# Transformer layer with token attention, state mixing and routed expert feed-forward

A Trainium2 kernel in raw Bass, and a series of changes to it. Each change is traced through the code, then its result is given.

The kernel runs four stages one after another, each with one program per engine, and orders the engines by hand-placed semaphores. `stage_qkv` loops over 8 batches, multiplies `xt` by `wqkv` into PSUM, cuts q and k into three BF16 parts and stores the parts and a ones-extended v in DRAM. `stage_attention` works through 4 units of 4 heads per batch: scores by query give the row maxima, scores by key are exponentiated into `probs`, and `add_pv` sums the weighted v and the row sum in the PSUM tensor `pv`. `copy_pv`, `turn_heads` and `normalise` then turn that sum and divide by the row sum. `stage_mix` and `stage_experts` follow, while SBUF such as `wg_e`, `wu_e` and `wd_e` is lent to the earlier stages through views like `q_rows`, `probs` and `v_unit`.

## The inputs

The reference program's inputs, by name, type and shape:

~~~text
x: float32 [8, 1, 512, 256]
cls_tok: float32 [1, 1, 256]
L0_tok_w_qkv: float32 [768, 256]
L0_tok_b_qkv: float32 [768]
L0_tok_w_out: float32 [256, 256]
L0_tok_b_out: float32 [256]
L0_attn_a_params: float32 [128]
L0_attn_B_w: float32 [256, 256]
L0_attn_C_w: float32 [256, 256]
L0_attn_D: float32 [256]
L0_ffn_Wg_s: float32 [512, 256]
L0_ffn_Wu_s: float32 [512, 256]
L0_ffn_Wd_s: float32 [256, 512]
L0_ffn_Wg: float32 [8, 512, 256]
L0_ffn_Wu: float32 [8, 512, 256]
L0_ffn_Wd: float32 [8, 256, 512]
L0_ffn_Wr: float32 [8, 256]
L0_ffn_rb: float32 [8]
~~~

## The kernel

This version passes the check below. Parts that the changes do not touch are left out, as marked.

~~~python
from contextlib import ExitStack
import numpy as np
import concourse.bass as bass
from concourse import mybir
FP32 = mybir.dt.float32
BF16 = mybir.dt.bfloat16
I32 = mybir.dt.int32
U32 = mybir.dt.uint32
ALU = mybir.AluOpType
ACT = mybir.ActivationFunctionType
AX = mybir.AxisListType
P = 128
B, S, D = 8, 512, 256
DC = D // P
TT = S // P
H, HD = 16, 16
G = 4
NG = H // G
PARTS = 3
Q_PART = (0, 0, 0, 1, 1, 2)
K_PART = (0, 1, 2, 0, 1, 0)
KROWS = HD * len(Q_PART)
SROWS = KROWS + PARTS
VW = 2 * HD
E = 8
F = 512
FC = F // P
T1 = S + 1
ROWS = B * T1
CAP = (ROWS + P - 1) // P
RING = 8
TILES = -(-((2 * ROWS + E * (P - 1)) // P) // RING) * RING
SPARE = TILES - 2 * ROWS // P
SLOTS = (E * CAP + SPARE) * P
EPS = 1e-5
def short(ap):
    return ap.bitcast(mybir.dt.float32r)
# ... lines 38 to 41 left out
def places(nc, ctx):
    def sb(name, shape, dtype):
        return ctx.enter_context(nc.sbuf_tensor(name, shape, dtype))
    def pb(name, shape, dtype):
        return ctx.enter_context(nc.psum_tensor(name, shape, dtype))
    def sem(name):
        return ctx.enter_context(nc.semaphore(name))
    return sb, pb, sem
def chain(eng, sem, start):
    count = [0]
    def link(instruction, wait=True):
        count[0] += 1
        instruction.then_inc(sem, 1)
        if wait:
            eng.wait_ge(sem, start + count[0])
    return link
def stage_qkv(nc, mem, dram):
    wqkv, bqk, bv = mem["wqkv"], mem["bqk"], mem["bv"]
    with ExitStack() as ctx:
        sb, pb, sem = places(nc, ctx)
        xt = mem["wu_e"][:, 0:2, :, :]
        qk_full, qk_rest = (mem["wu_e"][:, n:n + 2, :, :].rearrange("p e c n -> p (e c) n") for n in (2, 4))
        qk_parts = sb("qk_parts", [P, 4, PARTS, S], BF16)
        v_ones = sb("v_ones", [P, TT, H, VW], FP32)
        qk_ps = pb("qk_ps", [P, 4, S], FP32)
        v_ps = pb("v_ps", [P, 2, 2, D], FP32)
        fold_ps = pb("fold_ps", [P, 2, S], FP32)
        b_w, c_T = mem["mix_ud"][:, 0:2, :], mem["mix_ud"][:, 2:4, :]
        to_planes, from_planes = mem["mix_u"][:, 0:2, :], mem["mix_u"][:, 2:4, :]
        a_col = sb("a_col", [P, 1], FP32)
        sine = sb("sine", [P, P], FP32)
        before_f = sb("before_f", [P, P], FP32)
        lam = sb("lam", [P, 4], FP32)
        weights_in = sem("weights_in")
        x_in = [sem(f"x_in{n}") for n in range(2)]
        x_used = [sem(f"x_used{n}") for n in range(2)]
        qk_out = [sem(f"qk_out{n}") for n in range(4)]
        cut = [sem(f"cut{n}") for n in range(4)]
        parts_stored = [sem(f"parts_stored{n}") for n in range(4)]
        qk_made = sem("qk_made")
        v_half_made = sem("v_half_made")
        cut_step = sem("cut_step")
        v_step = sem("v_step")
        v_stored = sem("v_stored")
        ones_set = sem("ones_set")
        later_in = sem("later_in")
        omega_made = sem("omega_made")
        folded = sem("folded")
        lam_step = sem("lam_step")
        filled = sem("filled")
        block = ctx.enter_context(nc.Block())
        later_loads = mem["later_loads"] + [
            (a_col[:, :], dram["a_params"]), (sine[:, :], dram["sine"]), (b_w[:, :, :], dram["b_w"]),
            (c_T[:, :, :], dram["c_T"]), (to_planes[:, :, :], dram["to_planes"]),
            (from_planes[:, :, :], dram["from_planes"]), (before_f[:, :], dram["before"])]
        @block.gpsimd
        def _(pool):
            pool.memset(v_ones[:, :, :, :], 1.0).then_inc(ones_set, 1)
            with pool.Fori(0, B // 2) as i:
                for par in range(2):
                    pool.wait_ge(x_used[par], i)
                    pool.wait_ge(ones_set, 1)
                    pool.dma_start(xt[:, par, :, :], dram["xT"][bass.ds(2 * i + par, 1), :, :, :]
                                   .rearrange("b c p t -> p (b c) t")).then_inc(x_in[par], 16)
            pool.memset(mem["max_parts"][:, :, :], 0.0).then_inc(ones_set, 1)
            pool.wait_ge(ones_set, 2)
            pool.memset(mem["k_rows"][KROWS:SROWS, :, :, :], 1.0)
        @block.sync
        def _(sp):
            for dst, src in mem["first_loads"]:
                sp.dma_start(dst, src).then_inc(weights_in, 16)
            for dst, src in later_loads:
                sp.dma_start(dst, src).then_inc(later_in, 16)
            sp.dma_start(dram["table"][0:SLOTS, :].rearrange("(p n) c -> p (n c)", p=P),
                         dram["table_init"].rearrange("(p n) c -> p (n c)", p=P)).then_inc(filled, 16)
            sp.wait_ge(lam_step, 1)
            sp.dma_start(dram["x_rows"][ROWS:ROWS + P, :], mem["zeros"][:, :]).then_inc(filled, 16)
            sp.dma_start(dram["out"][ROWS:ROWS + P, :], mem["zeros"][:, :]).then_inc(filled, 16)
            def store(b):
                for j in range(4):
                    sp.wait_ge(cut[j], b + 1)
                    sp.dma_start(
                        dram["qk"][bass.ds(b, 1), j // 2, :, (j % 2) * P:(j % 2 + 1) * P, :]
                        .rearrange("b s p n -> p (b s) n"), qk_parts[:, j, :, :]).then_inc(parts_stored[j], 16)
                sp.wait_ge(v_step, TT * b + TT)
                sp.dma_start(dram["v"][bass.ds(b, 1), :, :].rearrange("b p n -> p (b n)"),
                             v_ones[:, :, :, :].rearrange("p t h w -> p (t h w)")).then_inc(v_stored, 16)
            with sp.Fori(0, B - 2) as b:
                store(b)
            for j in range(4):
                sp.wait_ge(parts_stored[j], 16)
            sp.wait_ge(v_stored, 16)
            load_unit(sp, mem, dram, 0, 0)
            store(B - 2)
            store(B - 1)
            for j in range(4):
                sp.wait_ge(parts_stored[j], 16 * B)
            sp.wait_ge(v_stored, 16 * B)
            sp.wait_ge(filled, 16 * 3)
        @block.tensor
        def _(pe):
            pe.wait_ge(weights_in, 16 * len(mem["first_loads"]))
            with pe.Fori(0, B // 2) as i:
                for par in range(2):
                    b = 2 * i + par
                    pe.wait_ge(x_in[par], 16 * i + 16)
                    for j in range(4):
                        pe.wait_ge(qk_out[j], b)
                        for c in range(DC):
                            mm = pe.matmul(qk_ps[:, j, :], wqkv[:, c, j * P:(j + 1) * P], xt[:, par, c, :],
                                           start=(c == 0), stop=(c == DC - 1))
                        mm.then_inc(qk_made, 1)
                    pe.wait_ge(v_step, TT * b)
                    for t in range(TT):
                        for c in range(DC):
                            mm = pe.matmul(v_ps[:, t // 2, t % 2, :], xt[:, par, c, t * P:(t + 1) * P],
                                           wqkv[:, c, 2 * D:3 * D], start=(c == 0), stop=(c == DC - 1))
                        if t == 1:
                            mm.then_inc(v_half_made, 1)
                    mm.then_inc(x_used[par], 1)
            pe.wait_ge(later_in, 16 * len(later_loads))
            for m in range(2):
                for c in range(2):
                    mm = pe.matmul(fold_ps[:, 0, m * D:(m + 1) * D], b_w[:, c, m * P:(m + 1) * P], to_planes[:, c, :],
                                   start=(c == 0), stop=(c == 1))
            mm.then_inc(folded, 1)
            for m in range(2):
                for c in range(2):
                    mm = pe.matmul(fold_ps[:, 1, m * D:(m + 1) * D], from_planes[:, c, m * P:(m + 1) * P], c_T[:, c, :],
                                   start=(c == 0), stop=(c == 1))
            mm.then_inc(folded, 1)
            pe.wait_ge(qk_out[0], B)
            pe.matmul(qk_ps[:, 0, 0:1], sine[:, :], a_col[:, :], start=True, stop=True).then_inc(omega_made, 1)
        @block.scalar
        def _(act):
            act.wait_ge(weights_in, 16 * len(mem["first_loads"]))
            with act.Fori(0, B) as b:
                for j in range(4):
                    act.wait_ge(cut[j], b)
                    act.wait_ge(qk_made, 4 * b + j + 1)
                    act.activation(qk_full[:, j, :], qk_ps[:, j, :], ACT.Identity,
                                   bias=bqk[:, j:j + 1]).then_inc(qk_out[j], 1)
            act.wait_ge(later_in, 16 * len(later_loads))
            act.activation(mem["identb"][:, :], mem["ident"][:, :], ACT.Copy)
            act.activation(mem["before"][:, :], before_f[:, :], ACT.Copy)
            for n, name in enumerate(("m1_T", "m2_T")):
                act.wait_ge(folded, n + 1)
                act.activation(mem[name][:, :, :], fold_ps[:, n, :].rearrange("p (m n) -> p m n", m=2), ACT.Copy)
        @block.vector
        def _(dve):
            dve.memset(mem["zeros"][:, :], 0.0)
            dve.memset(mem["minus_half"][:, :], -0.5)
            dve.memset(mem["all_ones"][:, :], 1.0)
            dve.memset(mem["ones_e"][:, :], 1.0)
            dve.memset(mem["cos"][:, 0:1], 1.0)
            dve.memset(mem["sin"][:, 0:1], 0.0).then_inc(lam_step, 1)
            dve.wait_ge(weights_in, 16 * len(mem["first_loads"]))
            dve.wait_ge(ones_set, 1)
            with dve.Fori(0, B // 2) as i:
                for par in range(2):
                    b = 2 * i + par
                    for j in range(4):
                        full, rest, parts = qk_full[:, j, :], qk_rest[:, j, :], qk_parts[:, j, :, :]
                        n = 12 * b + 3 * j
                        dve.wait_ge(parts_stored[j], 16 * b)
                        dve.wait_ge(qk_out[j], b + 1)
                        dve.tensor_copy(parts[:, 0, :], full).then_inc(cut_step, 1)
                        dve.wait_ge(cut_step, n + 1)
                        dve.tensor_tensor(rest, full, parts[:, 0, :], ALU.subtract).then_inc(cut_step, 1)
                        dve.wait_ge(cut_step, n + 2)
                        dve.tensor_copy(parts[:, 1, :], rest).then_inc(cut_step, 1)
                        dve.wait_ge(cut_step, n + 3)
                        dve.tensor_tensor(parts[:, 2, :], rest, parts[:, 1, :], ALU.subtract).then_inc(cut[j], 1)
                    dve.wait_ge(v_stored, 16 * b)
                    for t in range(TT):
                        if t < 2:
                            dve.wait_ge(v_half_made, b + 1)
                        else:
                            dve.wait_ge(x_used[par], i + 1)
                        dve.tensor_tensor(v_ones[:, t, :, 0:HD],
                                          v_ps[:, t // 2, t % 2, :].rearrange("p (h d) -> p h d", h=H),
                                          bv[:, :].rearrange("p (h d) -> p h d", h=H), ALU.add).then_inc(v_step, 1)
            w, w2, den, num = (lam[:, n:n + 1] for n in range(4))
            power = mem["power"]
            link = chain(dve, lam_step, 1)
            dve.wait_ge(omega_made, 1)
            link(dve.tensor_copy(w, qk_ps[:, 0, 0:1]))
            link(dve.tensor_tensor(w2, w, w, ALU.mult))
            link(dve.tensor_scalar(den, w2, 1.0, None, ALU.add))
            link(dve.reciprocal(den, den))
            link(dve.tensor_scalar(num, w2, -1.0, 1.0, ALU.mult, ALU.add))
            link(dve.tensor_tensor(power[:, 0, 0:1], num, den, ALU.mult))
            link(dve.tensor_scalar(w, w, -2.0, None, ALU.mult))
            link(dve.tensor_tensor(power[:, 0, 1:2], w, den, ALU.mult))
LOADS = 2 * len(Q_PART) + 1
def load_unit(sp, mem, dram, b, g, v_used=None):
    q_rows, k_rows, v_unit, done = mem["q_rows"], mem["k_rows"], mem["v_unit"], mem["unit_in"][g]
    for which, rows, order in ((0, q_rows, Q_PART), (1, k_rows, K_PART)):
        for n, s in enumerate(order):
            sp.dma_start(rows[HD * n:HD * (n + 1), g, :, :],
                         dram["qk"][bass.ds(b, 1), which, s, G * HD * g:G * HD * (g + 1), :]
                         .rearrange("b (h d) n -> d (b h) n", h=G)).then_inc(done, 16)
    if v_used is not None:
        sp.wait_ge(v_used, b)
    sp.dma_start(v_unit[:, g, :, :, :].rearrange("p t h w -> p t (h w)"),
                 dram["v"][bass.ds(b, 1), :, :].rearrange("b p (t n) -> p (b t) n", t=TT)
                 [:, :, G * VW * g:G * VW * (g + 1)]).then_inc(done, 16)
def raise_powers(pool, link, mem, scratch, k):
    cos, sin, power = mem["cos"], mem["sin"], mem["power"]
# ... lines 251 to 253 left out
    for to, part, by in ((0, cos, pc), (1, sin, ps), (2, cos, ps), (3, sin, pc)):
        link(pool.tensor_tensor(scratch[:, to, 0:m], part[:, 0:m], by.to_broadcast([P, m]), ALU.mult))
    link(pool.tensor_tensor(cos[:, n:n + m], scratch[:, 0, 0:m], scratch[:, 1, 0:m], ALU.subtract))
    link(pool.tensor_tensor(sin[:, n:n + m], scratch[:, 2, 0:m], scratch[:, 3, 0:m], ALU.add))
    if n < S:
        link(pool.tensor_tensor(scratch[:, 4, 0:2], power[:, k, :], power[:, k, :], ALU.mult))
        link(pool.tensor_tensor(power[:, k + 1, 0:1], scratch[:, 4, 0:1], scratch[:, 4, 1:2], ALU.subtract))
        link(pool.tensor_tensor(scratch[:, 4, 2:3], pc, ps, ALU.mult))
        link(pool.tensor_tensor(power[:, k + 1, 1:2], scratch[:, 4, 2:3], scratch[:, 4, 2:3], ALU.add))
def stage_attention(nc, mem, dram):
    ident, identb = mem["ident"], mem["identb"]
    with ExitStack() as ctx:
        sb, pb, sem = places(nc, ctx)
        q_rows, k_rows, v_unit, unit_in = (mem[n] for n in ("q_rows", "k_rows", "v_unit", "unit_in"))
        max_parts = mem["max_parts"]
        probs = mem["probs"]
# ... lines 270 to 277 left out
        by_key = pb("by_key", [P, 2, S], FP32)
        pv = pb("pv", [P, S], FP32)
        turned = pb("turned", [P, S], FP32)
        unit_used = [sem(f"unit_used{n}") for n in range(NG)]
# ... lines 282 to 285 left out
        query_scored = sem("query_scored")
        max_taken = sem("max_taken")
        max_split = sem("max_split")
        max_turned = sem("max_turned")
        max_copied = sem("max_copied")
        key_scored = sem("key_scored")
        pv_copied = sem("pv_copied")
        heads_turned = sem("heads_turned")
        sum_inv = sem("sum_inv")
        heads_done = sem("heads_done")
        heads_stored = mem["heads_stored"]
        first_in = sem("first_in")
        block = ctx.enter_context(nc.Block())
        turned_max = turned[:, 0:P // 2].bitcast(BF16)
        LAST = B - 1
        @block.gpsimd
        def _(pool):
            def split_max(b, g):
                u, rows = NG * b + g, neg_max[:, g % 2, :]
                pool.wait_ge(max_taken, G * TT // 2 * (u + 1))
                pool.wait_ge(max_turned, u)
                pool.sem_inc(split_step)
                pool.tensor_copy(max_parts[:, 0, :], rows).then_inc(max_split, 1)
                pool.wait_ge(max_split, 4 * u + 1)
                pool.tensor_tensor(neg_rest[:, :], rows, max_parts[:, 0, :], ALU.subtract).then_inc(max_split, 1)
                pool.wait_ge(max_split, 4 * u + 2)
                pool.sem_inc(split_step)
                pool.tensor_copy(max_parts[:, 1, :], neg_rest[:, :]).then_inc(max_split, 1)
                pool.wait_ge(max_split, 4 * u + 3)
                pool.tensor_tensor(max_parts[:, 2, :], neg_rest[:, :], max_parts[:, 1, :],
                                   ALU.subtract).then_inc(max_split, 1)
            def place_max(b, g):
                pool.wait_ge(max_copied, NG * b + g + 1)
# ... lines 319 to 336 left out
            for g in range(NG):
# ... lines 338 to 340 left out
                for k in ((4, 5), (6, 7), (8,), (9,))[g]:
                    raise_powers(pool, link, mem, turned_by, k)
            with pool.Fori(1, LAST) as b:
                batch(b)
            batch(LAST)
        @block.sync
        def _(sp):
            def reload_unit(b, g):
                sp.wait_ge(key_scored, G * TT * (NG * b + g - NG + 1))
                load_unit(sp, mem, dram, b, g, unit_used[g])
            def store_heads(b):
                sp.wait_ge(heads_done, NG * b + NG)
                sp.dma_start(dram["heads"][bass.ds(b, 1), :, :].rearrange("b p n -> p (b n)"),
                             heads[:, :, :].rearrange("p t n -> p (t n)")).then_inc(heads_stored, 16)
            for g in range(1, NG):
                load_unit(sp, mem, dram, 0, g)
            with sp.Fori(1, B) as b:
                for g in range(NG):
                    reload_unit(b, g)
                store_heads(b - 1)
            sp.dma_start(mem["heads_in"][:, :, :].rearrange("p t n -> p (t n)"), dram["heads"][0, :, :]).then_inc(first_in, 16)
            sp.wait_ge(first_in, 16)
            store_heads(LAST)
        def before(b, g):
            return (b, g - 1) if g else (b - 1, NG - 1)
        def key_tile(j):
            return j // 8 * 2 + j % 2
        LATE_PV = {3: 2, 7: 3}
        EARLY_PV = {11: 0, 15: 1}
        QUERIES = (1, 2, 1, 0)
        @block.tensor
        def _(pe):
# ... lines 373 to 380 left out
            def score_by_key(b, g, j):
                kt, h = key_tile(j), j // 2 % G
                pe.wait_ge(exp_done[j % 2], G * TT // 2 * (NG * b + g) + j // 2)
                pe.matmul(by_key[:, j % 2, :], k_rows[0:SROWS, g, h, kt * P:(kt + 1) * P],
                          q_rows[0:SROWS, g, h, :], start=True, stop=True).then_inc(key_scored, 1)
            def add_pv(b, g, kt):
                u = NG * b + g
                if kt == 0:
                    pe.wait_ge(pv_copied, u)
                if kt % 2 == 0:
                    for buf in range(2):
                        pe.wait_ge(exp_done[buf], G * TT // 2 * u + G + 2 * kt)
                for h in range(G):
                    mm = pe.matmul(pv[VW * h:VW * (h + 1), :], v_unit[:, g, kt, h, :],
                                   probs[:, G * (kt // 2) + h, kt % 2, :], start=(kt == 0), stop=(kt == TT - 1))
                if kt == TT - 1:
                    mm.then_inc(unit_used[g], 1)
            def turn_max(b, g):
                u = NG * b + g
                pe.wait_ge(max_split, 4 * u + 4)
                if not (isinstance(u, int) and u < 3):
                    pe.wait_ge(heads_done, u - 2)
                pe.transpose(turned_max, max_parts[:, :, :].rearrange("p s n -> p (s n)"),
                             identb[:, :]).then_inc(max_turned, 1)
            def turn_heads(b, g, maxima):
                pe.wait_ge(pv_copied, NG * b + g + 1)
# ... lines 407 to 432 left out
                    if j == 9 and prev:
                        turn_heads(bp, gp, next_max)
                    if j in LATE_PV and prev:
                        add_pv(bp, gp, LATE_PV[j])
                    if j in EARLY_PV:
                        add_pv(b, g, EARLY_PV[j])
            for g in range(2):
                pe.wait_ge(unit_in[g], 16 * LOADS)
                for k in range(G * TT):
                    score_by_query(0, g, k)
                    if g == 1 and k == 3:
                        turn_max(0, 0)
            for g in range(NG):
                unit(0, g)
            with pe.Fori(1, LAST) as b:
                for g in range(NG):
                    unit(b, g)
            for g in range(NG):
                unit(LAST, g)
            for kt in LATE_PV.values():
                add_pv(LAST, NG - 1, kt)
            turn_heads(LAST, NG - 1, False)
        @block.vector
        def _(dve):
            def take_max(b, g, n):
                u = NG * b + g
                if n == 0 and not (isinstance(u, int) and u < 2):
                    dve.wait_ge(max_split, 4 * (u - 1))
                dve.wait_ge(query_scored, u * G * TT + 2 * n + 2)
                dve.tensor_reduce(neg_max[:, g % 2, 2 * n:2 * n + 2], by_query[:, 2 * (n % 2):2 * (n % 2) + 2, :], AX.X,
                                  ALU.max, negate=True).then_inc(max_taken, 1)
            def normalise(b, g):
                u = NG * b + g
                cols = turned[:, :].rearrange("p (t h w) -> p t h w", t=TT, h=G)
                dve.wait_ge(heads_turned, u + 1)
                dve.reciprocal(row_sum[:, :, :], cols[:, :, :, HD]).then_inc(sum_inv, 1)
                dve.wait_ge(sum_inv, u + 1)
                if g == 0:
                    dve.wait_ge(heads_stored, 16 * b)
                dve.tensor_tensor(heads[:, :, G * HD * g:G * HD * (g + 1)].rearrange("p t (h w) -> p t h w", h=G),
                                  cols[:, :, :, 0:HD],
                                  row_sum[:, :, :].unsqueeze(3).to_broadcast([P, TT, G, HD]),
                                  ALU.mult).then_inc(heads_done, 1)
            def unit(b, g):
                b2, g2 = b + (g + 2) // NG, (g + 2) % NG
                ahead = not (isinstance(b2, int) and b2 > LAST)
                prev = not (isinstance(b, int) and b == 0 and g == 0)
                for n in range(G * TT // 2):
                    if ahead:
                        take_max(b2, g2, n)
                    if n == 5 and prev:
                        normalise(*before(b, g))
            for g in range(2):
                for n in range(G * TT // 2):
                    take_max(0, g, n)
            for g in range(NG):
                unit(0, g)
            with dve.Fori(1, LAST) as b:
                for g in range(NG):
                    unit(b, g)
            for g in range(NG):
                unit(LAST, g)
            normalise(LAST, NG - 1)
        @block.scalar
        def _(act):
            def copy_max(b, g):
                u = NG * b + g
                act.wait_ge(max_turned, u + 1)
                if not (isinstance(u, int) and u < 1):
                    bp, gp = before(b, g)
                    act.wait_ge(max_in[gp], 16 * bp + 16)
                act.activation(max_rows[:, :], turned_max[0:PARTS * G * TT, :], ACT.Copy).then_inc(max_copied, 1)
            def exponentials(b, g, j):
                act.wait_ge(key_scored, G * TT * (NG * b + g) + j + 1)
                act.activation(probs[:, key_tile(j) // 2 * G + j // 2 % G, j % 2, :], by_key[:, j % 2, :], ACT.Exp,
                               scale=float(HD) ** -0.5).then_inc(exp_done[j % 2], 1)
            def copy_pv(b, g):
                act.wait_ge(unit_used[g], b + 1)
                act.wait_ge(heads_turned, NG * b + g)
                act.activation(heads_T[:, :], pv[:, :], ACT.Copy).then_inc(pv_copied, 1)
            def unit(b, g):
                b1, g1 = b + (g + 1) // NG, (g + 1) % NG
                for j in range(G * TT):
                    exponentials(b, g, j)
                    if j == 1 and not (isinstance(b1, int) and b1 > LAST):
                        copy_max(b1, g1)
                    if j == 7 and not (isinstance(b, int) and b == 0 and g == 0):
                        copy_pv(*before(b, g))
            copy_max(0, 0)
            for g in range(NG):
                unit(0, g)
            with act.Fori(1, LAST) as b:
                for g in range(NG):
                    unit(b, g)
            for g in range(NG):
                unit(LAST, g)
            copy_pv(LAST, NG - 1)
# ... lines 530 to 543 left out
TOP_STEPS = 14
# ... lines 545 to 551 left out
SLOT_STEPS = 8
POOL_CUTS = ((0, 1, 2), (11, 14))
DVE_CUTS = ((3, 4), (5, 6, 7, 8, 9, 10, 12, 13, 15))
def shorten_weights(act, mem, n):
    w, part = (mem[("wg_" if n < E else "wu_") + name] for name in ("e", "short"))
    act.activation(short(part[:, n % E, :, :]), w[:, n % E, :, :], ACT.Copy).then_inc(mem["ev_cut"]["shortened"], 1)
def cut_weights(eng, mem, n):
    w, part, rest = (mem[("wg_" if n < E else "wu_") + name] for name in ("e", "short", "rest"))
    eng.wait_ge(mem["ev_cut"]["shortened"], n + 1)
    return eng.tensor_tensor(short(rest[:, n % E, :, :]), w[:, n % E, :, :], part[:, n % E, :, :], ALU.subtract)
def stage_mix(nc, mem, dram):
    ident = mem["ident"]
    with ExitStack() as ctx:
# ... lines 565 to 614 left out
        def _(sp):
            def step(b, par, prev, this, nxt):
                if nxt:
                    sp.wait_ge(mem["heads_stored"], 16 * B)
                    sp.wait_ge(ev["heads_turned"], b + 1)
                    sp.dma_start(heads[:, :, :].rearrange("p t n -> p (t n)"),
                                 dram["heads"][bass.ds(b + 1, 1), :, :].rearrange("b p n -> p (b n)")
                                 ).then_inc(ev["heads_in"], 16)
                if not prev:
                    for name, rows, done in (("x_rows", cls_u2, "cls_h2"), ("out", cls_h, "cls_done")):
                        sp.wait_ge(ev[done], 2 if name == "x_rows" else 1)
                        sp.dma_start(dram[name][0:ROWS, :].rearrange("(b t) n -> b t n", t=T1)[:, 0, :],
                                     rows[0:B, :]).then_inc(ev["cls_stored"], 16)
                if this:
                    for name in ("wg_e", "wu_e", "wd_e"):
                        sp.dma_start(mem[name][:, bass.ds(b, 1), :, :], dram[name][:, bass.ds(b, 1), :, :]
                                     ).then_inc(mem["experts_in"], 16)
                    sp.wait_ge(ev["u2_done"], b + 1)
                    sp.dma_start(dram["x_rows"][bass.ds(T1 * b + 1, S), :].rearrange("(t p) n -> p t n", p=P),
                                 u[:, :, :]).then_inc(ev["u2_stored"], 16)
                if prev:
                    sp.wait_ge(ev["acc_done"], 2 * b)
                    sp.dma_start(out_rows[bass.ds(T1 * b - T1 + 1, S), :].rearrange("(t p) n -> p t n", p=P),
                                 h2[:, 1 - par, :, :]).then_inc(ev["acc_stored"], 16)
            batches(sp, step)
            sp.wait_ge(ev["u2_stored"], 16 * B)
# ... lines 641 to 688 left out
        def _(act):
# ... lines 690 to 693 left out
            def copy_turned(to, b, turned, copied):
                act.wait_ge(ev[turned], b + 1)
                act.activation(to[:, :, :], turn[:, :, :], ACT.Copy).then_inc(ev[copied], 1)
            def class_copy(n, to, bank):
                act.wait_ge(ev["cls_turned"], n + 1)
                act.activation(to, cls_ps[bank][:, 0:D].rearrange("p (c n) -> p c n", c=2), ACT.Copy).then_inc(ev["cls_copied"], 1)
            def step(b, par, prev, this, nxt):
                if this:
# ... lines 702 to 874 left out
        def _(dve):
# ... lines 876 to 898 left out
            def normalise(b, rows, which):
                dve.wait_ge(ev[f"pow{which}"], b + 1)
                for t in range(TT):
                    last = dve.tensor_scalar(u[:, t, :], rows[:, t, :], mv[:, t, 0:1], rstd[:, t:t + 1],
                                             ALU.subtract, ALU.mult)
                last.then_inc(ev["u_done" if which == 1 else "u2_done"], 1)
# ... lines 905 to 921 left out
            def step(b, par, prev, this, nxt):
# ... lines 923 to 944 left out
                if this:
# ... lines 946 to 949 left out
                    dve.wait_ge(ev["y_made"], 2 * b)
                    scan(dve.tensor_tensor(hidden[:, 0, :], back[:, 0, :], back[:, 1, :], ALU.subtract), wait=False)
                    dve.tensor_tensor(hidden[:, 1, :], back[:, 2, :], back[:, 3, :], ALU.add).then_inc(ev["state_done"], 1)
                if not prev:
# ... lines 954 to 989 left out
            def class_norm(n, to, done):
# ... lines 991 to 993 left out
                dve.wait_ge(ev["cls_pow"], n + 1)
                dve.tensor_scalar(to, cls_h, cls_mv[:, n, 0:1], cls_rstd[:, n:n + 1], ALU.subtract, ALU.mult).then_inc(ev[done], 1)
            def class_mix():
                class_norm(0, cls_u, "cls_u")
# ... lines 998 to 1054 left out
def stage_experts(nc, mem, dram):
    ident = mem["ident"]
    R = RING
    X = 4
    with ExitStack() as ctx:
# ... lines 1060 to 1082 left out
        LOOPS = TILES // R
        @block.sync
        def _(sp):
            def load_slot(i, r):
                q = sp.value_load(tile_i[0:1, 0, bass.ds(R * i + r, 1)], min_val=0, max_val=SLOTS // P - 1)
                sp.dma_start(slot[:, r, :], dram["table"][bass.ds(q * P, P), :]).then_inc(slot_in[r], 16)
            for r in range(R):
                load_slot(0, r)
            with sp.Fori(0, LOOPS - 1) as i:
                for r in range(R):
                    sp.wait_ge(y_added, 16 * (R * i + r + 1))
                    load_slot(i + 1, r)
            sp.wait_ge(y_added, 16 * TILES)
        @block.gpsimd
        def _(pool):
            def gather(i, r):
                pool.wait_ge(slot_in[r % R], 16 * (i + r // R) + 16)
                if not (isinstance(i, int) and i == 0 and r < X):
                    pool.wait_ge(ev["x_turned"], R * i + r - X + 1)
                pool.sem_inc(ev["dma_begun"])
                pool.indirect_dma_start(
                    out=x_in[:, r % X, :], out_offset=None, in_=dram["x_rows"],
                    in_offset=bass.IndirectOffsetOnAxis(ap=slot[:, r % R, 0:1].bitcast(U32), axis=0)
                ).then_inc(x_gathered[r % X], 16)
            def add(i, r):
                pool.wait_ge(ev["y_done"], R * i + r + 1)
                pool.wait_ge(y_added, 16 * (R * i + r))
                pool.sem_inc(ev["dma_begun"])
                pool.indirect_dma_start(
                    out=dram["out"], in_=y[:, r % 2, :], in_offset=None, compute_op=ALU.add,
                    out_offset=bass.IndirectOffsetOnAxis(ap=slot[:, r, 0:1].bitcast(U32), axis=0)
                ).then_inc(y_added, 16)
            pool.wait_ge(mem["acc_stored"], 16 * B)
            for r in range(X):
                gather(0, r)
            for n in POOL_CUTS[1]:
                cut_weights(pool, mem, n).then_inc(mem["ev_cut"]["pool"], 1)
                pool.wait_ge(mem["ev_cut"]["pool"], len(POOL_CUTS[0]) + POOL_CUTS[1].index(n) + 1)
            with pool.Fori(0, LOOPS - 1) as i:
                for r in range(R):
                    add(i, r)
                    gather(i, r + X)
            for r in range(R):
                add(LOOPS - 1, r)
                if r < R - X:
                    gather(LOOPS - 1, r + X)
# ... lines 1129 to 1187 left out
        def _(act):
            def silu(t, par):
                act.wait_ge(ev["gate_made"], t + 1)
                if not (isinstance(t, int) and t == 0):
                    act.wait_ge(ev["acts_done"], t - 1)
                act.activation(gate[:, par, :], ps_up[:, par, 0, :], ACT.Silu).then_inc(ev["silu"], 1)
            def body(i, last):
                for r in range(R):
                    t, par = R * i + r, r % 2
                    if not (last and r == R - 1):
                        silu(t + 1, 1 - par)
                    act.wait_ge(ev["acts_turned"], t + 1)
                    act.wait_ge(ev["down_made"], t)
                    act.activation(acts_T[:, :, :], ps_a[:, :].rearrange("p (m n) -> p m n", m=FC),
                                   ACT.Copy).then_inc(ev["aT_copied"], 1)
            for n in range(E, 2 * E):
                if n == 2 * E - 1:
                    act.wait_ge(mem["acc_stored"], 16 * B)
                shorten_weights(act, mem, n)
            silu(0, 0)
            with act.Fori(0, LOOPS - 1) as i:
                body(i, False)
            body(LOOPS - 1, True)
        @block.vector
        def _(dve):
            def copy_x(t, par):
                dve.wait_ge(ev["x_turned"], t + 1)
                if not (isinstance(t, int) and t < 2):
                    dve.wait_ge(ev["up_made"], t - 1)
                turned = ps_x[:, 0:D].rearrange("p (c n) -> p c n", c=DC)
                dve.tensor_copy(short(x_T[:, par, :, :]), turned).then_inc(ev["xT_copied"], 1)
                dve.wait_ge(ev["xT_copied"], t + 1)
                dve.tensor_tensor(short(x_rest[:, par, :, :]), turned, x_T[:, par, :, :], ALU.subtract).then_inc(ev["x_cut"], 1)
            def act(t, par):
                dve.wait_ge(ev["silu"], t + 1)
                dve.wait_ge(ev["up_made"], t + 1)
                if not (isinstance(t, int) and t == 0):
                    dve.wait_ge(ev["acts_turned"], t - 1)
                dve.tensor_tensor(acts[:, par, :], gate[:, par, :], ps_up[:, par, 1, :], ALU.mult).then_inc(ev["acts_done"], 1)
            def weigh(i, r):
                dve.wait_ge(ev["down_made"], R * i + r + 1)
                if not (isinstance(i, int) and i == 0 and r < 2):
                    dve.wait_ge(y_added, 16 * (R * i + r - 1))
                dve.tensor_scalar(y[:, r % 2, :], ps_y[:, r % 2, 0:D], slot[:, r, 1:2].bitcast(FP32), None,
                                  ALU.mult).then_inc(ev["y_done"], 1)
            def body(i, last):
                for r in range(R):
                    t, par = R * i + r, r % 2
                    if not (last and r >= R - 2):
                        copy_x(t + 2, par)
                    if not (last and r == R - 1):
                        act(t + 1, 1 - par)
                    weigh(i, r)
            for n in DVE_CUTS[1]:
                cut_weights(dve, mem, n).then_inc(mem["ev_cut"]["dve"], 1)
            copy_x(0, 0)
            copy_x(1, 1)
            act(0, 0)
            body(0, False)
            with dve.Fori(1, LOOPS - 1) as i:
                body(i, False)
            body(LOOPS - 1, True)
INPUTS = ("x", "cls_tok", "L0_tok_w_qkv", "L0_tok_b_qkv", "L0_tok_w_out", "L0_tok_b_out", "L0_attn_a_params",
          "L0_attn_B_w", "L0_attn_C_w", "L0_attn_D", "L0_ffn_Wg_s", "L0_ffn_Wu_s", "L0_ffn_Wd_s", "L0_ffn_Wg",
          "L0_ffn_Wu", "L0_ffn_Wd", "L0_ffn_Wr", "L0_ffn_rb")
def laid_out(x, cls_tok, w_qkv, b_qkv, w_out, b_out, a_params, b_w, c_w, d, wg_s, wu_s, wd_s, wg, wu, wd, wr, rb):
    def chunks(w):
        return w.reshape(-1, P, w.shape[-1]).transpose(1, 0, 2)
    def experts(w):
        return w.transpose(0, 2, 1).reshape(E, -1, P, w.shape[1]).transpose(2, 0, 1, 3)
    w = w_qkv.reshape(H, 3, HD, D).transpose(3, 1, 0, 2).reshape(D, 3 * D)
    bias = b_qkv.reshape(H, 3, HD).transpose(1, 0, 2).reshape(3, D)
    return {
# ... lines 1261 to 1263 left out
        "d": d.reshape(1, D), "wg_s": chunks(wg_s.T), "wu_s": chunks(wu_s.T), "wd_s": chunks(wd_s.T),
        "wg_e": experts(wg), "wu_e": experts(wu), "wd_e": experts(wd), "wr_T": chunks(wr.T), "rb": rb.reshape(1, E),
    }
def constants():
# ... lines 1268 to 1280 left out
    return {
# ... lines 1282 to 1287 left out
        "iota_e": np.tile(np.arange(E, dtype=f32), (P, 1)),
        "slot0": np.tile(np.arange(E, dtype=f32) * CAP * P, (P, 1)),
# ... lines 1290 to 1293 left out
        "tile_index": np.tile(np.arange(TILES, dtype=f32), (P, 1)),
        "tile_rows": np.tile(np.arange(TILES, dtype=f32) * P, (P, 1)),
    }
def program(nc, dram):
    with ExitStack() as ctx:
# ... lines 1299 to 1312 left out
        others = (
# ... lines 1314 to 1320 left out
                ("max_parts", [P, P // (G * TT), G * TT], BF16))
        for name, shape, dtype in (("ident", [P, P], FP32), ("wd_e", [P, E, FC, D], FP32), ("tile_i", [P, 2, TILES], I32)):
            mem[name] = sb("k_" + name, shape, dtype)
        with ExitStack() as later:
            for name in ("wg_rest", "wu_rest", "wg_short", "wu_short"):
                mem[name] = later.enter_context(nc.sbuf_tensor(name, [P, E, DC, F], FP32))
        until_cut = ctx.enter_context(ExitStack())
        for name in ("wg_e", "wu_e"):
            mem[name] = until_cut.enter_context(nc.sbuf_tensor("k_" + name, [P, E, DC, F], FP32))
        until_mixed = ctx.enter_context(ExitStack())
        sb2, _, _ = places(nc, until_mixed)
        for name in ("heads_in", "mix_heads_T", "mix_h", "mix_u_T", "mix_state", "mix_hidden", "mix_ud", "mix_u"):
            mem[name] = sb2("k_" + name, [P, TT, D], FP32)
        for name, shape, dtype in [(name, shape, FP32) for name, (shape, _) in kept.items()] + list(others):
            if name not in mem:
                mem[name] = sb2("k_" + name, shape, dtype)
        rows = mem["wg_e"][:, :, :, :].bitcast(BF16).rearrange("p g c (a s) -> p g (c a) s", s=S)
        mem["q_rows"], mem["k_rows"] = rows[:, 0:NG, :, :], rows[:, NG:2 * NG, :, :]
        mem["probs"] = mem["wu_e"][:, :, :, :]
        mem["heads"] = mem["wd_e"][:, 2, :, :]
        mem["v_unit"] = mem["wd_e"][:, 0:2, :, :].rearrange("p e m n -> p (e m n)").rearrange(
            "p (g t h w) -> p g t h w", g=NG, t=TT, h=G)
        loads = [(mem[name][tuple(slice(None) for _ in shape)], src) for name, (shape, src) in kept.items()]
        mem["later_loads"] = loads
        with ExitStack() as first:
            sb1, _, _ = places(nc, first)
            for name, shape in (("wqkv", [P, DC, 3 * D]), ("bqk", [P, 4]), ("bv", [P, D])):
                mem[name] = sb1("k_" + name, shape, FP32)
            mem["unit_in"] = [sem(f"unit_in{n}") for n in range(NG)]
            mem["first_loads"] = [(mem["wqkv"][:, :, :], dram["wqkv"]), (mem["bqk"][:, :], dram["bqk"]),
                                  (mem["bv"][:, :], row("bv"))]
            stage_qkv(nc, mem, dram)
        stage_attention(nc, mem, dram)
# ... lines 1354 to 1357 left out
def kernel(**inputs):
    import concourse.bacc as _bacc
    from concourse.bass_utils import run_bass_kernel_spmd as _run
    arrays = dict(constants(), **laid_out(*(np.asarray(inputs[name]) for name in INPUTS)))
    arrays = {name: np.ascontiguousarray(a) for name, a in arrays.items()}
    nc = _bacc.Bacc("TRN2", target_bir_lowering=False, num_devices=1)
    dram = {name: nc.dram_tensor("in_" + name, a.shape, mybir.dt.from_np(a.dtype), kind="ExternalInput").ap()
            for name, a in arrays.items()}
    for name, shape, dtype in (
            ("qk", (B, 2, PARTS, D, S), BF16), ("v", (B, P, TT * H * VW), FP32), ("heads", (B, P, TT * D), FP32),
            ("x_rows", (ROWS + P, D), FP32), ("table", (SLOTS + 2 * P, 2), I32)):
        dram[name] = nc.dram_tensor("kept_" + name, shape, dtype, kind="Internal").ap()
    dram["out"] = nc.dram_tensor("out_rows", (ROWS + P, D), FP32, kind="ExternalOutput").ap()
# ... lines 1371 to 1374 left out
~~~

## The check

Each version is built for the chip and then run in the instruction-level simulator with its race detector on. The run must end, and the outputs must be finite and agree with the reference within bounds. A version can fail by a data race (a PSUM bank conflict among them), a semaphore race, a deadlock, NaN or inf, wrong values, a read of memory that it has not written, or a refusal by the build. The simulator fills memory that was never written with NaN and refuses most reads of bytes that still belong to an earlier tile.

## Change 1, to the kernel above

This one passes the check and is taken as given; a later change starts from it.

~~~diff
--- before.py
+++ after.py
@@ -1338,7 +1338,7 @@
         mem["q_rows"], mem["k_rows"] = rows[:, 0:NG, :, :], rows[:, NG:2 * NG, :, :]
         mem["probs"] = mem["wu_e"][:, :, :, :]
         mem["heads"] = mem["wd_e"][:, 2, :, :]
-        mem["v_unit"] = mem["wd_e"][:, 0:2, :, :].rearrange("p e m n -> p (e m n)").rearrange(
+        mem["v_unit"] = mem["wd_e"][:, 0:2, :, :].rearrange("p e m n -> p (e m n)")[:, 0:NG * TT * G * VW].rearrange(
             "p (g t h w) -> p g t h w", g=NG, t=TT, h=G)
         loads = [(mem[name][tuple(slice(None) for _ in shape)], src) for name, (shape, src) in kept.items()]
         mem["later_loads"] = loads
~~~

## Change 2, on top of change 1

~~~diff
--- before.py
+++ after.py
@@ -21,7 +21,8 @@
 K_PART = (0, 1, 2, 0, 1, 0)
 KROWS = HD * len(Q_PART)
 SROWS = KROWS + PARTS
-VW = 2 * HD
+VW = HD + 1
+PV_ROWS = 32
 E = 8
 F = 512
 FC = F // P
@@ -60,7 +61,7 @@
     with ExitStack() as ctx:
         sb, pb, sem = places(nc, ctx)
         xt = mem["wu_e"][:, 0:2, :, :]
-        qk_full, qk_rest = (mem["wu_e"][:, n:n + 2, :, :].rearrange("p e c n -> p (e c) n") for n in (2, 4))
+        qk_rest = mem["wu_e"][:, 2:4, :, :].rearrange("p e c n -> p (e c) n")
         qk_parts = sb("qk_parts", [P, 4, PARTS, S], BF16)
         v_ones = sb("v_ones", [P, TT, H, VW], FP32)
         qk_ps = pb("qk_ps", [P, 4, S], FP32)
@@ -80,7 +81,8 @@
         parts_stored = [sem(f"parts_stored{n}") for n in range(4)]
         qk_made = sem("qk_made")
         v_half_made = sem("v_half_made")
-        cut_step = sem("cut_step")
+        high_made = sem("high_made")
+        middle_made = sem("middle_made")
         v_step = sem("v_step")
         v_stored = sem("v_stored")
         ones_set = sem("ones_set")
@@ -175,12 +177,20 @@
         @block.scalar
         def _(act):
             act.wait_ge(weights_in, 16 * len(mem["first_loads"]))
+            def high_part(b, j):
+                act.wait_ge(parts_stored[j], 16 * b)
+                act.wait_ge(qk_made, 4 * b + j + 1)
+                act.activation(qk_parts[:, j, 0, :], qk_ps[:, j, :], ACT.Identity,
+                               bias=bqk[:, j:j + 1]).then_inc(high_made, 1)
+            def middle_part(b, j):
+                act.wait_ge(qk_out[j], b + 1)
+                act.activation(qk_parts[:, j, 1, :], qk_rest[:, j, :], ACT.Copy).then_inc(middle_made, 1)
             with act.Fori(0, B) as b:
-                for j in range(4):
-                    act.wait_ge(cut[j], b)
-                    act.wait_ge(qk_made, 4 * b + j + 1)
-                    act.activation(qk_full[:, j, :], qk_ps[:, j, :], ACT.Identity,
-                                   bias=bqk[:, j:j + 1]).then_inc(qk_out[j], 1)
+                high_part(b, 0)
+                for j in range(1, 4):
+                    high_part(b, j)
+                    middle_part(b, j - 1)
+                middle_part(b, 3)
             act.wait_ge(later_in, 16 * len(later_loads))
             act.activation(mem["identb"][:, :], mem["ident"][:, :], ACT.Copy)
             act.activation(mem["before"][:, :], before_f[:, :], ACT.Copy)
@@ -197,21 +207,23 @@
             dve.memset(mem["sin"][:, 0:1], 0.0).then_inc(lam_step, 1)
             dve.wait_ge(weights_in, 16 * len(mem["first_loads"]))
             dve.wait_ge(ones_set, 1)
+            def rest(b, j):
+                dve.wait_ge(cut[j], b)
+                dve.wait_ge(high_made, 4 * b + j + 1)
+                dve.scalar_tensor_tensor(qk_rest[:, j, :], qk_ps[:, j, :], bqk[:, j:j + 1], qk_parts[:, j, 0, :],
+                                         ALU.add, ALU.subtract).then_inc(qk_out[j], 1)
+            def low_part(b, j):
+                dve.wait_ge(middle_made, 4 * b + j + 1)
+                dve.tensor_tensor(qk_parts[:, j, 2, :], qk_rest[:, j, :], qk_parts[:, j, 1, :],
+                                  ALU.subtract).then_inc(cut[j], 1)
             with dve.Fori(0, B // 2) as i:
                 for par in range(2):
                     b = 2 * i + par
-                    for j in range(4):
-                        full, rest, parts = qk_full[:, j, :], qk_rest[:, j, :], qk_parts[:, j, :, :]
-                        n = 12 * b + 3 * j
-                        dve.wait_ge(parts_stored[j], 16 * b)
-                        dve.wait_ge(qk_out[j], b + 1)
-                        dve.tensor_copy(parts[:, 0, :], full).then_inc(cut_step, 1)
-                        dve.wait_ge(cut_step, n + 1)
-                        dve.tensor_tensor(rest, full, parts[:, 0, :], ALU.subtract).then_inc(cut_step, 1)
-                        dve.wait_ge(cut_step, n + 2)
-                        dve.tensor_copy(parts[:, 1, :], rest).then_inc(cut_step, 1)
-                        dve.wait_ge(cut_step, n + 3)
-                        dve.tensor_tensor(parts[:, 2, :], rest, parts[:, 1, :], ALU.subtract).then_inc(cut[j], 1)
+                    rest(b, 0)
+                    for j in range(1, 4):
+                        rest(b, j)
+                        low_part(b, j - 1)
+                    low_part(b, 3)
                     dve.wait_ge(v_stored, 16 * b)
                     for t in range(TT):
                         if t < 2:
@@ -295,6 +307,7 @@
         heads_done = sem("heads_done")
         heads_stored = mem["heads_stored"]
         first_in = sem("first_in")
+        pv_zeroed = sem("pv_zeroed")
         block = ctx.enter_context(nc.Block())
         turned_max = turned[:, 0:P // 2].bitcast(BF16)
         LAST = B - 1
@@ -391,7 +404,7 @@
                     for buf in range(2):
                         pe.wait_ge(exp_done[buf], G * TT // 2 * u + G + 2 * kt)
                 for h in range(G):
-                    mm = pe.matmul(pv[VW * h:VW * (h + 1), :], v_unit[:, g, kt, h, :],
+                    mm = pe.matmul(pv[PV_ROWS * h:PV_ROWS * h + VW, :], v_unit[:, g, kt, h, :],
                                    probs[:, G * (kt // 2) + h, kt % 2, :], start=(kt == 0), stop=(kt == TT - 1))
                 if kt == TT - 1:
                     mm.then_inc(unit_used[g], 1)
@@ -482,6 +495,7 @@
                         take_max(b2, g2, n)
                     if n == 5 and prev:
                         normalise(*before(b, g))
+            dve.memset(pv[:, :], 0.0).then_inc(pv_zeroed, 1)
             for g in range(2):
                 for n in range(G * TT // 2):
                     take_max(0, g, n)
~~~

The change narrows `VW` to 17, keeps heads 32 rows apart in `pv` after a memset, and splits the q/k cutting between the scalar and vector engines. Two things are to be checked: whether `qk_out[j]` rises only after both readers of `qk_ps[:, j, :]` have finished, and whether the `pv` memset is ordered before the first `add_pv` matmul and `copy_pv` read.

`qk_ps` is [P, 4, S] in FP32, so each `j` is one 2 KiB bank with two readers per batch. On the scalar engine `high_part` reads it and adds 1 to `high_made`; its calls run j = 0, 1, 2, 3, so call (b, j) is increment 4b + j + 1. On the vector engine `rest` waits `dve.wait_ge(high_made, 4 * b + j + 1)`, reads the bank again, and its completion raises `qk_out[j]`. The refill behind `pe.wait_ge(qk_out[j], b)` follows both reads.

`dve.memset(pv[:, :], 0.0)` is the stage's first vector instruction. Eight `tensor_reduce` calls for unit 0 come after it and raise `max_taken` to 8; the Trainium skill's page "PSUM — Partial Sum Buffer" calls VectorE's queue a strict FIFO and says that an increment attached to an engine instruction fires on its completion, so a count of 8 means that the memset is over. `split_max` waits for that 8 and gives four `max_split` increments, and `turn_max(0, 0)` awaits 4 before `unit(0, 0)` on the tensor queue. Every `add_pv` follows, and `copy_pv` awaits `unit_used[g]` from `add_pv`. The matmuls write rows 32h to 32h + 16, so the other rows stay zero.

Verdict: it passes the check.

Result: the version passed the check.

## Change 3, on top of change 2

~~~diff
--- before.py
+++ after.py
@@ -61,7 +61,7 @@
     with ExitStack() as ctx:
         sb, pb, sem = places(nc, ctx)
         xt = mem["wu_e"][:, 0:2, :, :]
-        qk_rest = mem["wu_e"][:, 2:4, :, :].rearrange("p e c n -> p (e c) n")
+        qk_full, qk_rest = (mem["wu_e"][:, n:n + 2, :, :].rearrange("p e c n -> p (e c) n") for n in (2, 4))
         qk_parts = sb("qk_parts", [P, 4, PARTS, S], BF16)
         v_ones = sb("v_ones", [P, TT, H, VW], FP32)
         qk_ps = pb("qk_ps", [P, 4, S], FP32)
@@ -98,16 +98,19 @@
             (from_planes[:, :, :], dram["from_planes"]), (before_f[:, :], dram["before"])]
         @block.gpsimd
         def _(pool):
+            def load_x(i, par):
+                pool.dma_start(xt[:, par, :, :], dram["xT"][bass.ds(2 * i + par, 1), :, :, :]
+                               .rearrange("b c p t -> p (b c) t")).then_inc(x_in[par], 16)
+            for par in range(2):
+                load_x(0, par)
             pool.memset(v_ones[:, :, :, :], 1.0).then_inc(ones_set, 1)
-            with pool.Fori(0, B // 2) as i:
-                for par in range(2):
-                    pool.wait_ge(x_used[par], i)
-                    pool.wait_ge(ones_set, 1)
-                    pool.dma_start(xt[:, par, :, :], dram["xT"][bass.ds(2 * i + par, 1), :, :, :]
-                                   .rearrange("b c p t -> p (b c) t")).then_inc(x_in[par], 16)
             pool.memset(mem["max_parts"][:, :, :], 0.0).then_inc(ones_set, 1)
             pool.wait_ge(ones_set, 2)
             pool.memset(mem["k_rows"][KROWS:SROWS, :, :, :], 1.0)
+            with pool.Fori(1, B // 2) as i:
+                for par in range(2):
+                    pool.wait_ge(x_used[par], i)
+                    load_x(i, par)
         @block.sync
         def _(sp):
             for dst, src in mem["first_loads"]:
@@ -455,6 +458,7 @@
                     score_by_query(0, g, k)
                     if g == 1 and k == 3:
                         turn_max(0, 0)
+            pe.wait_ge(pv_zeroed, 1)
             for g in range(NG):
                 unit(0, g)
             with pe.Fori(1, LAST) as b:
~~~

The change issues the first two `xt` loads ahead of the gpsimd memsets, loops over the remaining loads afterwards, re-creates the `qk_full` view, and makes the tensor engine wait on `pv_zeroed`. Two things are to be checked: whether each reload of `xt[:, par]` follows the last matmul reading its earlier contents, and whether the earlier `max_parts` and `k_rows` memsets touch no bytes in use.

`xt[:, par]` receives batch 2i + par. `load_x(0, par)` covers i = 0 and `pool.Fori(1, B // 2)` covers i = 1, 2, 3, so each `x_in[par]` gets 4 × 16 = 64, the count of the tensor engine's last pass. Reload i stands behind `pool.wait_ge(x_used[par], i)`. `x_used[par]` rises on the final `v_ps` matmul of a pass, and the Trainium skill's page "TensorE: Matmul & The Clock Gate" states that matmuls finish in program order, so i increments mean that i passes of reads are over.

`max_parts` is a tensor that no other line of `stage_qkv` touches. `k_rows[KROWS:SROWS]` is partitions 96 to 98 of `wg_e`; `load_unit` fills partitions 0 to 95, and `xt` and `qk_rest` lie in `wu_e`. `ones_set` now reaches 2 early, yet 1 still means `v_ones`: by the Trainium skill's "GPSIMD Engine Reference" each core finishes its share in turn, and completion needs all eight.

`pe.wait_ge(pv_zeroed, 1)` awaits a memset that waits on nothing, and no line uses `qk_full`.

Verdict: it passes the check.

Result: the version passed the check.

## Change 4, on top of change 2

~~~diff
--- before.py
+++ after.py
@@ -98,13 +98,12 @@
             (from_planes[:, :, :], dram["from_planes"]), (before_f[:, :], dram["before"])]
         @block.gpsimd
         def _(pool):
+            def load_x(i, par):
+                pool.dma_start(xt[:, par, :, :], dram["xT"][bass.ds(2 * i + par, 1), :, :, :]
+                               .rearrange("b c p t -> p (b c) t")).then_inc(x_in[par], 16)
+            for par in range(2):
+                load_x(0, par)
             pool.memset(v_ones[:, :, :, :], 1.0).then_inc(ones_set, 1)
-            with pool.Fori(0, B // 2) as i:
-                for par in range(2):
-                    pool.wait_ge(x_used[par], i)
-                    pool.wait_ge(ones_set, 1)
-                    pool.dma_start(xt[:, par, :, :], dram["xT"][bass.ds(2 * i + par, 1), :, :, :]
-                                   .rearrange("b c p t -> p (b c) t")).then_inc(x_in[par], 16)
             pool.memset(mem["max_parts"][:, :, :], 0.0).then_inc(ones_set, 1)
             pool.wait_ge(ones_set, 2)
             pool.memset(mem["k_rows"][KROWS:SROWS, :, :, :], 1.0)
@@ -455,6 +454,7 @@
                     score_by_query(0, g, k)
                     if g == 1 and k == 3:
                         turn_max(0, 0)
+            pe.wait_ge(pv_zeroed, 1)
             for g in range(NG):
                 unit(0, g)
             with pe.Fori(1, LAST) as b:
~~~

The change replaces the gpsimd load loop with two `load_x(0, par)` calls ahead of the memsets and makes the tensor engine wait on `pv_zeroed` before its first `unit`. Two things are to be checked: whether `pv_zeroed` is raised without depending on work behind that wait, and whether `x_in[par]` reaches the count the tensor engine awaits in every pass of its `Fori(0, B // 2)`.

`pv_zeroed` has one increment, on `dve.memset(pv[:, :], 0.0)`. That memset is the vector engine's first instruction in `stage_attention` and stands behind no wait. `pe.wait_ge(pv_zeroed, 1)` therefore asks for nothing that the tensor engine has still to do, and it closes no circle.

`x_in[par]` is raised only inside `load_x`, and the calls are now `load_x(0, 0)` and `load_x(0, 1)`, 16 each. The tensor engine's `pe.Fori(0, B // 2)` makes 4 passes, and `pe.wait_ge(x_in[par], 16 * i + 16)` asks for 16, 32, 48 and 64. Pass 0 consumes batches 0 and 1. At i = 1, par = 0 the wait needs 32 and `x_in[0]` holds 16; after its loads gpsimd has only three memsets and one wait in this stage, so nothing is left that could add to it.

The tensor engine stops with `qk_made` at 2 × 4 = 8. `high_part(2, 0)` needs 9, so `high_made` stays at 8 and `rest(2, 0)` needs 9. `cut[0]` stays at 2, and the sync engine's `store(2)` needs 3. Every engine is held behind the missing load.

Verdict: it deadlocks.

Result: the version deadlocked.

~~~text
DeadlockException: Deadlock detected!
simulate(): machine quiescent with 7 timeline(s) still parked — deadlock:
  The program has branches, so an instruction said to be still to come may never run.
  Core 0: PE is stuck at I-193 (RegisterAlu, just before kernel.py:152): x_in0 (Sem111) is 16 and must be >= 32. Everything found on this core that adds to it has run; PL I-52 (DMACopy, kernel.py:102) is the last in program order.
  Core 0: PL is stuck at I-445 (EventSemaphore, just after kernel.py:109): barrier_Pool_Activation_PE_DVE_SP_gather (Sem96) is 0 and must be >= 4. PE I-438 (Drain, just before kernel.py:390) would add 1, but comes 48 instructions after I-193, where PE is stuck; 15 more instructions would add to it.
[cut]
~~~
